# A change to a kernel

A Trainium2 kernel in raw Bass. Each change is traced through the code before it is run; then its result is given, and at the end why.

## The inputs

The reference program's inputs, by name, type and shape:

~~~text
x: float32 [3125, 128]
src: int32 [103125]
dst: int32 [103125]
L0_gnn_Wl1: float32 [128, 128]
L0_gnn_bl1: float32 [128]
L0_gnn_Wr1: float32 [128, 128]
L0_gnn_Wl2: float32 [128, 128]
L0_gnn_bl2: float32 [128]
L0_gnn_Wr2: float32 [128, 128]
L1_gnn_W_self: float32 [128, 128]
L1_gnn_b_self: float32 [128]
L1_gnn_W_neigh: float32 [128, 128]
L1_gnn_b_neigh: float32 [128]
L2_gnn_W_neigh1: float32 [128, 128]
L2_gnn_W_self1: float32 [128, 128]
L2_gnn_b_self1: float32 [128]
L2_gnn_W_neigh2: float32 [128, 128]
L2_gnn_W_self2: float32 [128, 128]
L2_gnn_b_self2: float32 [128]
L2_gnn_W_neigh3: float32 [128, 128]
L2_gnn_W_self3: float32 [128, 128]
L2_gnn_b_self3: float32 [128]
L3_gnn_Wq: float32 [128, 128]
L3_gnn_bq: float32 [128]
L3_gnn_Wk: float32 [128, 128]
L3_gnn_bk: float32 [128]
L3_gnn_Wv: float32 [128, 128]
L3_gnn_bv: float32 [128]
L3_gnn_Wo: float32 [128, 128]
L3_gnn_bo: float32 [128]
L3_gnn_gamma1: float32 [128]
L3_gnn_beta1: float32 [128]
L3_gnn_gamma2: float32 [128]
L3_gnn_beta2: float32 [128]
~~~

## The kernel

This version passes the check below. Parts that the changes do not touch are left out, as marked.

~~~python
from contextlib import ExitStack
import concourse.bass as bass
from concourse import mybir
F32 = mybir.dt.float32
BF16 = mybir.dt.bfloat16
I32 = mybir.dt.int32
ALU = mybir.AluOpType
ACT = mybir.ActivationFunctionType
AX = mybir.AxisListType
ENG = mybir.EngineType
P = 128
N = 3125
E = 103125
D = 128
H = 8
DH = D // H
NT = -(-N // P)
NP = NT * P
NA = 3136
CR = 7
NC = P * CR
WP = 12
UB = 8
GB = 4
TB = -(-(-(-E // P)) // (2 * UB))
GC = 4
# ... lines 27 to 38 left out
EARLY = 20
PAD_DST = 4096
# ... lines 41 to 47 left out
LAG = {0: (0, 1, 0, 2), 1: (0, 1, 0, 1), 2: (1, 2, 3, 3), 3: (1, 2, 0, 2), 4: (0, 0, 0, 1), 5: (0, 0, 0, 1), 6: (0, 1, 0, 1)}
# ... lines 49 to 55 left out
class Num:
    def __init__(self, c, k=None, m=2):
        self.c, self.k, self.m = c, k, m
    def __add__(self, n):
        return Num(self.c + n, self.k, self.m)
    def __sub__(self, n):
        return self + -n
    def value(self, scale=1):
        return self.c * scale if self.k is None else self.k * (self.m * scale) + self.c * scale
    def slot(self, n=2):
        return self.c % n
    def count(self, engine, sem, held=None):
        if self.c > 0:
            engine.wait_ge(sem, self.value())
            if held is not None:
                engine.sem_inc(held, 1)
    def landed(self, engine, sems, held=None):
        if self.c >= 0:
            n = len(sems)
            turn = (self.c // n + 1) * 16
            engine.wait_ge(sems[self.slot(n)], turn if self.k is None else self.k * (self.m // n * 16) + turn)
            if held is not None:
                engine.sem_inc(held, 1)
class Chain:
    def __init__(self, engine, sem):
        self.engine, self.sem, self.steps, self.turned = engine, sem, 0, 0
# ... lines 82 to 89 left out
    def step(self, ins):
        self.start(ins)
        self.settle()
# ... lines 93 to 102 left out
        before = chain.steps
# ... lines 104 to 112 left out
        before = chain.steps
# ... lines 114 to 128 left out
def rows(tensor, dt):
    return tensor[bass.ds(dt.value(P), P), :]
ALL = tuple(range(PASSES))
def program(nc, t):
    with ExitStack() as ctx:
# ... lines 134 to 136 left out
        v.base = dram("window_starts", (NC,), I32)
# ... lines 138 to 144 left out
        v.ident = ctx.enter_context(nc.sbuf_tensor("ident", [P, P], F32))
# ... lines 146 to 148 left out
        v.odd = ctx.enter_context(nc.sbuf_tensor("odd_edges", [1, 1], I32))
        v.bases = ctx.enter_context(nc.sbuf_tensor("group_bases", [1, LEAD + NG + 4], I32))
        v.iota = ctx.enter_context(nc.sbuf_tensor("iota_f", [P, P], F32))
        v.lane = ctx.enter_context(nc.sbuf_tensor("lane_f", [P, 1], F32))
        counts = ctx.enter_context(nc.sbuf_tensor("counts", [P, NT * NA + D], BF16))
        build_counts(nc, t, v, counts)
        odd = nc.values_load(v.odd[0:1, 0:1], min_val=0, max_val=1,
                             skip_runtime_bounds_check_because="a maximum of comparisons")
        with nc.If(odd < 1):
            dense_layers(nc, t, v, counts)
            attention(nc, t, v, counts)
        with nc.Else():
            dense_layers(nc, t, v, counts, by_edge=True)
            attention_by_edge(nc, t, v, counts)
class Room:
    def __init__(self, whole, start=0):
        self.whole, self.at = whole, start
    def take(self, name, shape, dt=F32):
# ... lines 167 to 172 left out
        assert self.at <= NT * NA + D, name
        piece = piece if dt == BF16 else piece.bitcast(dt)
        names = "abcd"[:len(shape) - 1]
        return piece.rearrange(f"p ({' '.join(names)}) -> p {' '.join(names)}", **dict(zip(names[1:], shape[2:])))
def phase(nc, stack, tag="", clear=False):
    handles = []
    def sb(name, shape, dt=F32):
        return stack.enter_context(nc.sbuf_tensor(name + tag, shape, dt))
    def ps(name, n):
        return [stack.enter_context(nc.psum_tensor(f"{name}{i}{tag}", [P, 512], F32)) for i in range(n)]
    def sem(name):
        if not clear:
            return stack.enter_context(nc.semaphore(name + tag))
        handles.append(nc.alloc_semaphore(name + tag))
        return handles[-1]
    if clear:
        def zero():
            nc.clear_and_free_semaphores(handles)
            nc.all_engine_barrier()
        stack.callback(zero)
    return sb, ps, sem
def build_counts(nc, t, v, counts):
    SB = 2 * GB
    KW = NT * WP
    MID = KW // 2
    with ExitStack() as ctx:
        sb, ps, sem = phase(nc, ctx, "_build", clear=True)
        dst_rows = sb("dst_rows", [P, CR, P], I32)
        dst_cols = sb("dst_cols", [P, NC], I32)
        src_cols = sb("src_cols", [P, NC], I32)
        start_f = sb("start_f", [P, CR])
        start_i = sb("start_i", [P, CR], I32)
        starts = sb("starts", [P, NC], I32)
        src_tile = sb("src_tile", [P, NC], I32)
        src_low = sb("src_low", [P, NC], I32)
        RINGED = SB * P
        key_low = sb("key_low", [P, RINGED + NC])
        key, low = key_low[:, 0:NC], key_low[:, RINGED:RINGED + NC]
# ... lines 211 to 221 stand in the diff
        square = key_low[:, :].bitcast(BF16)[:, 0:2 * SB * P].rearrange("p (g s n) -> p g s n", g=2, s=SB)
        STREAM = TB * UB
# ... lines 224 to 229 stand in the diff
        col_base = sb("col_base", [P, NC], I32)
        row_rel = src_low[:, NC // 2:NC].bitcast(BF16).rearrange("p (g e) -> p g e", g=CR)
        col_rel = col_base[:, :].bitcast(F32)
        base_row = sb("group_first", [1, LEAD + NG + 4], I32)
        gap = sb("gap", [1, NG])
        gap_flag = sb("gap_flag", [1, 2])
        worst_row = src_low[0:1, 0:P].bitcast(F32)
        place = iota_b[:, MID:MID + P]
        cols = counts[:, 0:NT * NA].rearrange("p (t n) -> p t n", n=NA)
        rows_in, cols_in, starts_out, starts_in = sem("rows_in"), sem("cols_in"), sem("starts_out"), sem("starts_in")
        consts, start_ready, keys_ready = sem("consts"), sem("start_ready"), sem("keys_ready")
        right_ready, mm_done, column_sums = sem("right_ready"), sem("mm_done"), sem("column_sums")
        diff_ready, squares_ready, left_ready = sem("diff_ready"), sem("squares_ready"), sem("left_ready")
# ... lines 243 to 248 stand in the diff
        def _(sp):
            sp.dma_start(dst_rows[:, :, :], t["dst_rows"].rearrange("p (g e) -> p g e", g=CR)).then_inc(rows_in, 16)
            sp.dma_start(dst_cols[:, :], t["dst_cols"]).then_inc(cols_in, 16)
            sp.dma_start(src_cols[:, :], t["src_cols"]).then_inc(cols_in, 16)
            for n, shift in enumerate((0, 1, DEG)):
                sp.dma_start(flat[:, n, :], t["dst_flat"][shift:shift + P * NC].rearrange("(p i) -> p i", p=P)).then_inc(flat_in, 16)
            sp.dma_start(row_base[:, :], t["chunk_first"].rearrange("(p g) -> p g", g=CR)).then_inc(bases_in, 16)
            sp.dma_start(col_base[:, :], t["chunk_first"].partition_broadcast(P)).then_inc(bases_in, 16)
            sp.dma_start(base_row[:, :], t["group_first"].rearrange("(a n) -> a n", a=1)).then_inc(bases_in, 16)
            sp.wait_ge(start_ready, 1)
# ... lines 259 to 264 stand in the diff
            sp.wait_ge(rel_out, 32)
# ... lines 266 to 285 stand in the diff
                lows = low_b[:, 0:2 * STREAM].rearrange("p (h m) -> p h m", h=2)[:, :, bass.ds(g.value(GB), BY_POOL)]
# ... lines 287 to 302 stand in the diff
            dve.wait_ge(cols_in, 32)
            chain.step(nc.vector.tensor_scalar(src_tile[:, :], src_cols[:, :], 7, None, ALU.arith_shift_right))
            chain.step(nc.vector.tensor_scalar(src_low[:, :], src_cols[:, :], P - 1, None, ALU.bitwise_and))
            chain.step(nc.vector.tensor_copy(low[:, :], src_low[:, :]))
            dve.wait_ge(bases_in, 48)
            chain.step(nc.vector.tensor_scalar(row_base[:, :], row_base[:, :], float(LASTBASE), None, ALU.min))
            chain.step(nc.vector.tensor_scalar(col_base[:, :], col_base[:, :], float(LASTBASE), None, ALU.min))
            chain.step(nc.vector.tensor_scalar(v.bases[:, :], base_row[:, :], float(LASTBASE), None, ALU.min))
            nc.vector.tensor_tensor(row_rel[:, :, :], dst_rows[:, :, :], row_base[:, :].unsqueeze(2).to_broadcast([P, CR, P]),
                                    ALU.subtract).then_inc(rel_ready, 1)
            nc.vector.tensor_tensor(col_rel[:, :], dst_cols[:, :], col_base[:, :], ALU.subtract).then_inc(rel_ready, 1)
            chain.step(nc.vector.tensor_tensor(gap[:, :], v.bases[:, LEAD + 1:LEAD + NG + 1], v.bases[:, LEAD:LEAD + NG], ALU.subtract))
            chain.step(nc.vector.tensor_reduce(gap_flag[:, 0:1], gap[:, :], AX.X, ALU.max))
            chain.step(nc.vector.tensor_scalar(gap_flag[:, 0:1], gap_flag[:, 0:1], float(P), None, ALU.is_gt))
            chain.step(nc.vector.tensor_scalar(gap_flag[:, 1:2], v.bases[:, LEAD + NG - 1:LEAD + NG], float(LASTBASE), None, ALU.is_lt))
            chain.step(nc.vector.tensor_tensor(gap_flag[:, 0:1], gap_flag[:, 0:1], gap_flag[:, 1:2], ALU.max))
            dve.wait_ge(rel_ready, 2)
            dve.wait_ge(starts_in, 16)
            pairs = [a[:, :].rearrange("p (c n) -> p c n", n=2) for a in (pair_rel, dst_cols, starts)]
            for n in range(2):
                chain.step(nc.vector.tensor_tensor(pairs[0][:, :, n:n + 1], pairs[1][:, :, n:n + 1], pairs[2][:, :, 0:1], ALU.subtract))
            chain.step(nc.vector.scalar_tensor_tensor(key[:, :], src_tile[:, :], float(WP), pair_rel[:, :], ALU.mult, ALU.add))
            chain.step(nc.vector.tensor_copy(low_b, low[:, :]))
            nc.vector.tensor_scalar(key_b, key[:, :], float(-MID), None, ALU.add).then_inc(keys_ready, 1)
            dve.wait_ge(keys_ready, 1)
            dve.wait_ge(consts, 1)
            dve.wait_ge(flat_in, 48)
# ... lines 330 to 351 stand in the diff
                                        keys.unsqueeze(2).to_broadcast([P, 2, KW, 4]), ALU.is_equal).then_inc(right_ready, 1)
            def turn(k, last=False):
# ... lines 354 to 377 stand in the diff
                (g - 1).count(act, left_ready)
                both = square[:, g.slot(), :, :].rearrange("p (h c) n -> p h (c n)", h=2)
                for h in range(2):
                    chunk = bass.ds(g.value(GB) + h * STREAM + BY_POOL, 1)
                    nc.scalar.activation(both[:, h, BY_POOL * P:GB * P], place, ACT.Square, bias=low[:, chunk],
# ... lines 383 to 387 left out
            def one_hot(g):
                act.wait_ge(squares_ready, g.value(3) + 3)
                if g.c > 1:
                    act.wait_ge(mm_done, (g - 1).value(GB))
                nc.scalar.activation(left[g.slot()][:, :, :], square[:, g.slot(), :, :], ACT.Relu, bias=one[:, :],
                                     scale=-1.0).then_inc(left_ready, 1)
            def step(g):
                two_squares(g + 1)
                one_hot(g)
                other_squares(g + 1)
            two_squares(Num(0))
            other_squares(Num(0))
            for j in range(UB // GB):
                step(Num(j))
            with act.Fori(0, TB - 2) as k:
                for j in range(UB // GB):
                    step(Num(UB // GB + j, k, UB // GB))
            step(Num(UB // GB * TB - 2))
# ... lines 406 to 415 stand in the diff
                    (g + 1).count(pe, left_ready)
                    for i in range(GB):
                        for c in (i // 2 * 2, i // 2 * 2 + 1):
# ... lines 419 to 424 stand in the diff
        sb, ps, sem = phase(nc, ctx, "_by_edge" if by_edge else "", clear=by_edge)
        def sems(name, n=2):
            return [sem(f"{name}{i}") for i in range(n)]
        y3 = [sb("y_parts0", [P, NT, YW + 2], BF16), sb("y_parts1", [P, NT, YW], BF16)]
        weights = [sb(f"weights{i}", [P, 2 * D]) for i in range(2)]
# ... lines 430 to 435 left out
        one = sb("one_f", [P, 1])
# ... lines 437 to 456 left out
        consts = sem("pass_consts")
# ... lines 458 to 466 left out
        z_in = counts[:, 0:4 * (YW + H)].bitcast(F32).rearrange("p (a n) -> p a n", a=2)
# ... lines 468 to 481 left out
        def sync_passes(sp, passes):
            def load_weights(p):
                for n, name in enumerate(WEIGHTS[p]):
                    sp.dma_start(weights[p % 2][:, n * D:n * D + D], t[name]).then_inc(w_in[p % 2], 16)
                for n, name in enumerate(BIASES[p]):
# ... lines 487 to 555 left out
                def step(dt):
                    load_next(p, dt)
                    stage(lambda d: store_x(p, d), dt, LAG[p][0] + 1)
                    stage(lambda d: store_h(p, d), dt, LAG[p][1] + 1)
                    stage(lambda d: store(p, d), dt, min(LAG[p][3] + 2, PEELED - 1))
                    stage(lambda d: store_queries(p, d), dt, PEELED - 1)
# ... lines 562 to 564 left out
            for sem_, n in ((s_st, nth(ALL, 6, Num(NT - 1))), (x_st, nth(X_OUT, 6, Num(NT - 1))), (h_st, Num(NT - 1)),
# ... lines 566 to 568 left out
        def pool_passes(pool, passes):
            chain = pool_chain
            if 0 in passes:
# ... lines 572 to 574 left out
                nc.gpsimd.memset(inv_root[:, :], -0.5).then_inc(consts, 1)
                pool.wait_ge(consts, 1)
            if by_edge:
                chain.step(nc.gpsimd.memset(z_in[:, :, :], 0.0))
                nc.gpsimd.memset(one[:, :], 1.0).then_inc(z_zeroed, 1)
# ... lines 580 to 602 left out
            def self_term(p, dt):
# ... lines 604 to 606 left out
                nc.gpsimd.tensor_tensor(s_out[:, n.slot(), 0:D], ys[:, n.slot(), D:2 * D], bias[p % 2][:, 0:D],
                                        ALU.add).then_inc(s_ready, 1)
            for p in passes:
                weights_landed(pool, p)
                if p == 2:
                    nc.gpsimd.tensor_tensor(bias[0][:, 0:D], bias[0][:, 0:D], bias[0][:, D:2 * D], ALU.add).then_inc(bias_summed, 1)
                    pool.wait_ge(bias_summed, 1)
                def step(dt):
                    new_x, norm, _, last = LAG[p]
                    if p < 6:
                        stage(lambda d: self_term(p, d), dt, last + 1)
                    stage(lambda d: h_norm(p, d), dt, norm)
                    stage(lambda d: deviation(p, d), dt, new_x)
                    stage(lambda d: sum_norm(p, d), dt, 0)
                over_tiles(chain, step, LAG[p][3] + 1)
        def tensor_passes(pe, passes):
            chain = pe_chain
            pe.wait_ge(consts, 1)
            def transpose(p, dt):
# ... lines 626 to 628 left out
                nc.tensor.transpose(t_bank[n.slot()][:, 0:P], h[:, n.slot(), :], v.ident[:, :]).then_inc(t_done, 1)
# ... lines 630 to 671 left out
            def neighbour_sum(p, dt):
                k = nth(S_IN, p, dt)
                begun = dt.k is None and dt.c < AHEAD
                if by_edge:
                    (k - (AHEAD - 1)).count(pe, z_read)
                    half = (k.c // 2 + 1) * 32
                    pe.wait_ge(z_ld[k.slot()], half if k.k is None else k.k * (k.m // 2 * 32) + half)
# ... lines 679 to 690 left out
                first = EARLY if begun else 0
# ... lines 692 to 705 left out
                def step(dt):
                    if p and (dt.k is not None or dt.c < NT):
                        neighbour_sum(p, dt)
                        return
                    filling = dt.k is None and NT <= dt.c and 0 < p < 6 and not by_edge
                    if filling and dt.c == NT:
                        begin(p + 1, FILL[p][0])
                    stage(lambda d: transpose(p, d), dt, TURNED[p])
                    if filling:
                        begin(p + 1, FILL[p][1])
                    stage(lambda d: products(p, d), dt, TURNED[p])
                    if filling:
                        begin(p + 1, FILL[p][2])
                    if p == 0 and not by_edge:
                        stage(source_for_first_tiles, dt, PEELED - 1)
# ... lines 721 to 725 left out
        def scalar_passes(act, passes):
            chain = act_chain
            act.wait_ge(consts, 1)
# ... lines 729 to 732 left out
            def turned(p, dt):
# ... lines 734 to 736 left out
                nc.scalar.activation(hT[:, n.slot(), :], t_bank[n.slot()][:, 0:P], ACT.Copy).then_inc(hT_ready, 1)
            def second(p, dt):
                n = nth(ALL, p, dt)
                if p < 6:
# ... lines 741 to 744 left out
                    nc.scalar.activation(y3[p % 2][:, bass.ds(dt.value(), 1), 0:D].rearrange("p a d -> p (a d)"),
                                         ys[:, n.slot(), 0:D], ACT.Copy).then_inc(ys_ready, 1)
            def query_part(p, dt):
                if p == 6:
# ... lines 749 to 753 left out
                    nc.scalar.activation(q_part[:, dt.slot(), 0:D], qkv[:, dt.slot(), 2 * D:3 * D], ACT.Copy,
                                         scale=float(DH) ** -0.5).then_inc(part_ready, 1)
# ... lines 756 to 793 left out
            def logs(p, dt):
                n = nth(ALL, p, dt)
                if p == 2:
                    (nth(SCALED, p, dt) + 1).count(act, clip_ready)
                    chain.step(nc.scalar.activation(col(n, LOG1), col(n, CLIP), ACT.Ln, bias=one[:, :]))
                    nc.scalar.activation(col(n, LOG2), col(n, CLIP), ACT.Ln, bias=one[:, :], scale=-1.0).then_inc(fn_ready, 1)
            def log_map(p, dt):
                n = nth(ALL, p, dt)
                h_out = h[:, n.slot(), :]
                if p == 2:
                    (dt + 1).count(act, fac_ready)
                    nc.scalar.activation(h_out, plain[:, n.slot(), :], ACT.Copy, scale=col(n, FAC)).then_inc(h_ready, 1)
            for p in passes:
                def step(dt):
                    new_x, norm, log, last = LAG[p]
                    if p in (0, 6):
                        stage(lambda d: turned(p, d), dt, TURNED[p])
                    stage(lambda d: log_map(p, d), dt, log)
                    if norm:
                        stage(lambda d: next_h(p, d), dt, norm)
                    stage(lambda d: tanh(p, d), dt, new_x)
                    if p not in (0, 6):
                        stage(lambda d: turned(p, d), dt, TURNED[p])
                    stage(lambda d: second(p, d), dt, last)
                    stage(lambda d: sum_squares(p, d), dt, 0)
                    stage(lambda d: logs(p, d), dt, norm)
                    if p == 6:
                        stage(lambda d: query_part(p, d), dt, last + 2)
                    if not norm:
                        stage(lambda d: next_h(p, d), dt, norm)
                over_tiles(chain, step, LAG[p][3] + 2 * (p == 6))
        def vector_passes(dve, passes):
# ... lines 826 to 828 left out
            def new_out(p, dt):
                n = nth(ALL, p, dt)
                this = out[:, n.slot(), :]
                if p:
# ... lines 833 to 840 left out
                    nc.vector.tensor_reduce(z_sum[:, :], z[:, 0:YW].rearrange("p (k d) -> p d k", k=PARTS), AX.X,
                                            ALU.add).then_inc(z_read, 1)
# ... lines 843 to 846 left out
                    nc.vector.scalar_tensor_tensor(this, z_sum[:, :], inv_now, s_in[:, k.slot(), :], ALU.mult,
                                                   ALU.add).then_inc(out_ready, 1)
            def new_x(p, dt):
# ... lines 850 to 855 left out
                if p:
# ... lines 857 to 867 left out
                    if p == 6:
                        nc.vector.tensor_tensor(x_now, this, x_now, ALU.add).then_inc(x_ready, 1)
                    else:
                        nc.vector.scalar_tensor_tensor(x_now, this, col(n, FAC), x_now, ALU.mult, ALU.add).then_inc(x_ready, 1)
# ... lines 872 to 877 left out
            def norm_bias(p, dt):
# ... lines 879 to 882 left out
                nc.vector.tensor_scalar(col(n, NB), col(n, MV.start), col(n, RSTD), -1.0, ALU.mult, ALU.mult).then_inc(nb_ready, 1)
# ... lines 884 to 890 left out
            def log_factor(p, dt):
                n = nth(ALL, p, dt)
                if p == 2:
                    (nth(SCALED, p, dt) + 1).count(dve, fn_ready)
                    chain.step(nc.vector.tensor_tensor(col(n, LOG1), col(n, LOG1), col(n, LOG2), ALU.subtract))
                    nc.vector.tensor_scalar(col(n, FAC), col(n, LOG1), 0.5, col(n, RMAX), ALU.mult, ALU.mult).then_inc(fac_ready, 1)
# ... lines 897 to 910 left out
            def biased(p, dt):
# ... lines 912 to 917 left out
                nc.vector.tensor_tensor(qkv[:, dt.slot(), 2 * D:3 * D], d_bank[n.slot()][:, 2 * D:3 * D], bq, ALU.add).then_inc(qkv_ready, 1)
            for p in passes:
# ... lines 920 to 922 left out
                def step(dt):
                    x, norm, log, last = LAG[p]
                    stage(lambda d: log_factor(p, d), dt, log)
                    if norm > x:
                        stage(lambda d: norm_bias(p, d), dt, norm)
                    if x:
                        stage(lambda d: new_x(p, d), dt, x)
                    stage(lambda d: new_out(p, d), dt, 0)
                    stage(lambda d: log_argument(p, d), dt, norm)
                    if not x:
                        stage(lambda d: new_x(p, d), dt, x)
                    stage(lambda d: second(p, d), dt, last + 1 + 2 * (p == 6))
                    if p == 6:
                        stage(lambda d: biased(p, d), dt, last + 1)
# ... lines 937 to 951 left out
def attention(nc, t, v, counts):
    RG = GS
# ... lines 954 to 957 left out
    with ExitStack() as ctx:
        room = Room(counts)
        sb, ps, sem = phase(nc, ctx)
# ... lines 961 to 993 left out
        consts = sem("a_consts")
# ... lines 995 to 1009 left out
        def over_steps(step, chain=None, per_turn=0):
            for i in range(PAIR):
                step(*steps_from(i))
            def turn(k):
                for i in range(PAIR):
                    step(*steps_from(PAIR + i, k))
# ... lines 1016 to 1023 left out
        def _(sp):
            sp.dma_start(src_cols[:, :], t["src_cols"]).then_inc(src_ld, 16)
            sp.dma_start(first_wide[:, :], t["group_first"].partition_broadcast(P)).then_inc(cols_ld, 16)
            def bases(pair, k=None):
                at = pair * 2 if k is None else k * 2 + pair * 2
                _, regs = nc.values_load_multi_w_load_instructions(
                    v.bases[0:1, bass.ds(at, 5)], engines=(ENG.SP,), min_val=0, max_val=LASTBASE,
                    skip_runtime_bounds_check_because="bounded above by the min, below by the node numbers")
                return regs
            def load_wide(g):
                (g - 1).count(sp, spread_ready, held)
                sp.dma_start(rel_wide[:, g.slot(), :], v.rel_rows[bass.ds(g.value(GE), GE)].partition_broadcast(P)).then_inc(
                    wide_ld[g.slot()], 16)
            def load_queries(g, base):
# ... lines 1038 to 1040 left out
                sp.dma_start(queries[:, g.slot(), :], v.query_parts[bass.ds(base, P), :]).then_inc(q_ld[g.slot()], 16)
            def load_h(g, base):
                (g - 1).count(sp, h1_ready, held)
                sp.dma_start(h_in[:, g.slot(), :], v.h[bass.ds(base, P), :]).then_inc(h_ld[g.slot()], 16)
            def load_x(g, base):
                (g - 1).count(sp, res_ready, held)
                sp.dma_start(x_in[:, g.slot(), :], v.x[2][bass.ds(base, P), :]).then_inc(x_ld[g.slot()], 16)
            def store(g, base):
# ... lines 1049 to 1052 left out
                sp.dma_start(t["out"][bass.ds(base, P), :], res[:, g.slot(), :]).then_inc(out_st, 16)
            def turn(g, regs, i):
                if group(g + 1):
                    load_wide(g + 1)
                    load_queries(g + 1, regs[i + 3])
                if group(g):
                    load_h(g, regs[i + 2])
                if group(g - 2):
                    store(g - 2, regs[i])
                if group(g):
                    load_x(g, regs[i + 2])
# ... lines 1064 to 1084 left out
        def _(pool):
            nc.gpsimd.memset(total[:, 1, :], 0.0).then_inc(consts, 1)
            nc.gpsimd.memset(ones_row[:, :], 1.0).then_inc(consts, 1)
            nc.gpsimd.memset(eps[:, :], EPS_LN).then_inc(consts, 1)
            def step(s, g, j):
                if sub(s):
                    (s + 1).count(pool, index_ready, held)
                    (s - (RG - 1)).count(pool, msg_done, held)
                    (s - (LEAD_OF_GATHERS - 1)).count(pool, prod_done, held)
                    for c in range(GC):
                        nc.gpsimd.indirect_dma_start(rows_kv[:, j, c, :], None, v.kv,
                                                     bass.IndirectOffsetOnAxis(index[:, j, c:c + 1], 0)).then_inc(gathered[j], 16)
            turn, turns = over_steps(step)
# ... lines 1098 to 1101 left out
        def _(act):
            chain = Chain(act, act_steps)
            act.wait_ge(src_ld, 16)
            def stage_index(s, j):
                nc.scalar.activation(index[:, j, :], src_cols[:, bass.ds(s.value(GC), GC)], ACT.Copy).then_inc(index_ready, 1)
            for j in range(RG - 1):
                stage_index(Num(j), j)
            act.wait_ge(consts, 3)
# ... lines 1110 to 1114 left out
            def step(s, g, j):
                if sub(s):
                    (s + 1).count(act, clip_done)
                    (s - 2).count(act, agg_done)
                    nc.scalar.activation(msg[:, s.slot(3), :, D:TW], clipped[:, s.slot(), :].rearrange("p (c h) -> p c h", c=GC),
                                         ACT.Exp).then_inc(exp_done, 1)
                if sub(s):
                    (s + 1).count(act, turned)
                    nc.scalar.activation(pick[:, s.slot(3), :, :], p_bank[s.slot()][:, :].rearrange("p (c n) -> p c n", c=GC),
                                         ACT.Copy).then_inc(pick_done, 1)
                if sub(s + (RG - 1)):
                    stage_index(s + (RG - 1), (j - 1) % RG)
                g1, g2 = g - 1, g - 2
                if j == 0 and group(g2):
                    (g2 + 1).count(act, t_done)
                    g2.count(act, c_done)
                    nc.scalar.activation(n2T[:, :], t_bank[:, 0:P], ACT.Identity, bias=beta2[:, :], scale=gamma2[:, :]).then_inc(n2T_ready, 1)
                if j == 2 and group(g1):
                    (g1 + 1).count(act, acc_done)
                    (g1 - 1).count(act, h1_ready)
                    nc.scalar.activation(total[:, g1.slot(), :], acc_bank[g1.slot()][:, 0:TW], ACT.Copy).then_inc(total_ready, 1)
                if j == 3 and group(g1):
                    rstd(g1, 0, var1, rstd1)
                if j == 4 and group(g1):
                    rstd(g1, 1, var2, rstd2)
# ... lines 1140 to 1142 left out
        def _(pe):
            pe.wait_ge(consts, 3)
            pe.wait_ge(eye_ready, 1)
            pe.wait_ge(w_ld, 96)
            def step(s, g, j):
# ... lines 1148 to 1182 left out
                if j == 0 and group(g2):
                    (g2 + 1).count(pe, n2_ready)
                    g2.count(pe, n2T_ready)
                    nc.tensor.transpose(t_bank[:, 0:P], n2[:, :], v.ident[:, :]).then_inc(t_done, 1)
# ... lines 1187 to 1191 left out
            turn, turns = over_steps(step)
# ... lines 1193 to 1196 left out
        def _(dve):
            chain = Chain(dve, dve_steps)
            dve.wait_ge(cols_ld, 16)
            nc.vector.tensor_copy(eye[:, :], v.ident[:, :]).then_inc(eye_ready, 1)
# ... lines 1201 to 1203 left out
            def spread_queries(g):
# ... lines 1205 to 1207 left out
                nc.vector.tensor_scalar(spread[:, g.slot(), :], rel_wide[:, g.slot(), :], v.lane[:, :], None,
                                        ALU.is_equal).then_inc(spread_ready, 1)
            def shift_nodes(g):
                (g - 1).count(dve, acc_done)
                nc.vector.tensor_scalar(shift[:, g.slot(), :], v.iota[:, :], shift_col[:, bass.ds(g.value(), 1)], None,
                                        ALU.is_equal).then_inc(shift_ready, 1)
            def attended(g):
# ... lines 1215 to 1221 left out
                nc.vector.tensor_tensor(h1[:, :], h1[:, :], h_in[:, g.slot(), :], ALU.add).then_inc(h1_ready, 1)
# ... lines 1223 to 1249 left out
            def result(g):
# ... lines 1251 to 1255 left out
                nc.vector.tensor_tensor(res[:, g.slot(), :], out_sum[:, :], x_in[:, g.slot(), :], ALU.add).then_inc(res_ready, 1)
            spread_queries(Num(0))
            dve.wait_ge(w_ld, 96)
            def step(s, g, j):
                s1 = s - 1
                if sub(s):
                    turn = (s.c // RG + 1) * 16 * GC
                    dve.wait_ge(gathered[j], turn if s.k is None else s.k * (PAIR // RG * 16 * GC) + turn)
                    (s + 1).count(dve, q_done)
                    nc.vector.tensor_tensor(prod[:, :].rearrange("p (c d) -> p c d", c=GC), q_bank[s.slot()][:, :].rearrange("p (c d) -> p c d", c=GC),
                                            rows_kv[:, j, :, 0:D], ALU.mult).then_inc(prod_done, 1)
                    (s + 1).count(dve, prod_done)
                    nc.vector.tensor_reduce(score[:, s.slot(), :], prod[:, :].rearrange("p (n d) -> p n d", d=DH), AX.X,
                                            ALU.add).then_inc(sum_done, 1)
                if sub(s1):
                    (s1 + 1).count(dve, exp_done)
                    wide = msg[:, s1.slot(3), :, :]
                    nc.vector.tensor_tensor(wide[:, :, 0:D].rearrange("p c (h d) -> p c h d", h=H),
                                            rows_kv[:, (j - 1) % RG, :, D:2 * D].rearrange("p c (h d) -> p c h d", h=H),
                                            wide[:, :, D:TW].unsqueeze(3).to_broadcast([P, GC, H, DH]), ALU.mult).then_inc(msg_done, 1)
                if sub(s):
                    (s + 1).count(dve, sum_done)
                    nc.vector.tensor_scalar(clipped[:, s.slot(), :], score[:, s.slot(), :], -5.0, 5.0, ALU.max, ALU.min).then_inc(clip_done, 1)
                g1, g2 = g - 1, g - 2
                if j == 1 and group(g + 1):
                    spread_queries(g + 1)
                if j == 0 and group(g):
                    shift_nodes(g)
                if j == 3 and group(g1):
                    attended(g1)
                if j == 4 and group(g1):
                    first_norm(g1)
                if j == 5 and group(g1):
                    second_norm(g1)
                if j == 2 and group(g2):
                    result(g2)
            over_steps(step, chain, 2 * 15)
            tail(step)
def add_by_edge(nc, t, v, sb, stack, tag, bank, table=None):
    attend = table is None
    _, _, sem = phase(nc, stack, f"_ge{tag}", clear=True)
    width = 2 * D if attend else YW
    dt = F32 if attend else BF16
    src_cols, dst_cols, low_cols = sb("src", [P, NC], I32), sb("dst", [P, NC], I32), sb("low", [P, NC], I32)
# ... lines 1300 to 1307 left out
    same, before = sb("same", [P, P], dt), sb("before", [P, P])
# ... lines 1309 to 1313 left out
    cols_in, consts, low_ready, zeroed, tables_ready, landed, row_in, staged = (sem(n) for n in ("cols_in", "consts", "low_ready", "zeroed", "tables_ready", "landed", "row_in", "staged"))
# ... lines 1315 to 1324 left out
    with nc.Block() as block:
        @block.sync
        def _(sp):
            sp.dma_start(src_cols[:, :], t["src_cols"]).then_inc(cols_in, 16)
            sp.dma_start(dst_cols[:, :], t["dst_cols"]).then_inc(cols_in, 16)
            sp.wait_ge(consts, 1)
# ... lines 1331 to 1335 left out
            def chunk(k):
                chunk_before(sp, k)
                sp.sem_inc(held, 1)
                sp.dma_start(dst_row[:, :], t["dst_flat"][bass.ds(k * P, P)].partition_broadcast(P)).then_inc(row_in, 16)
# ... lines 1340 to 1342 left out
        def _(pool):
# ... lines 1344 to 1347 left out
            nc.gpsimd.affine_select(out=lower[:, :], in_=ones[:, :], compare_op=ALU.is_gt, fill=0.0, base=0,
                                    pattern=[[-1, P]], channel_multiplier=1).then_inc(consts, 1)
            pool.wait_ge(tables_ready, 1)
            def chunk(k):
                pool.wait_ge(staged, k + 1)
                pool.sem_inc(held, 1)
                nc.gpsimd.indirect_dma_start(rows_in[:, :], None, v.kv if attend else v.y_table,
                                             bass.IndirectOffsetOnAxis(index[:, 0:1], 0)).then_inc(got, 16)
                nc.gpsimd.indirect_dma_start(old[:, :], None, v.totals, bass.IndirectOffsetOnAxis(index[:, 1:2], 0)).then_inc(got, 16)
                if attend:
                    nc.gpsimd.indirect_dma_start(q_rows[:, :], None, v.q_table,
                                                 bass.IndirectOffsetOnAxis(index[:, 1:2], 0)).then_inc(got, 16)
# ... lines 1360 to 1365 left out
        def _(act):
            act.wait_ge(cols_in, 32)
            act.wait_ge(low_ready, 1)
            def chunk(k):
                chunk_before(act, k)
                nc.scalar.activation(index[:, 0:1], src_cols[:, bass.ds(k, 1)], ACT.Copy).then_inc(held, 1)
                nc.scalar.activation(index[:, 1:2], low_cols[:, bass.ds(k, 1)], ACT.Copy).then_inc(staged, 1)
# ... lines 1373 to 1377 left out
        def _(pe):
# ... lines 1379 to 1387 left out
        def _(dve):
# ... lines 1389 to 1391 left out
            nc.vector.tensor_copy(dst_f[:, :], dst_cols[:, :]).then_inc(low_ready, 1)
            dve.wait_ge(low_ready, 1)
            dve.wait_ge(consts, 1)
            def chunk(k):
# ... lines 1396 to 1402 left out
                if attend:
# ... lines 1404 to 1409 left out
                    nc.vector.tensor_tensor(msg[:, 0:D].rearrange("p (h d) -> p h d", h=H),
                                            rows_in[:, D:2 * D].rearrange("p (h d) -> p h d", h=H),
                                            msg[:, D:TW].unsqueeze(2).to_broadcast([P, H, DH]), ALU.mult).then_inc(msg_ready, 1)
# ... lines 1413 to 1428 left out
def attention_by_edge(nc, t, v, work):
    with ExitStack() as ctx:
# ... lines 1431 to 1435 left out
        with ExitStack() as edge:
# ... lines 1437 to 1440 left out
            with nc.Block() as block:
                @block.sync
                def _(sp):
# ... lines 1444 to 1449 left out
                def _(dve):
# ... lines 1451 to 1455 left out
                def _(pe):
# ... lines 1457 to 1461 left out
                def _(act):
# ... lines 1463 to 1467 left out
def finish(nc, t, v, sums, tag=""):
    with ExitStack() as ctx:
        sb, ps, sem = phase(nc, ctx, tag)
# ... lines 1471 to 1490 left out
        w_in, consts = sem("f_w_in"), sem("f_consts")
# ... lines 1492 to 1500 left out
        def _(sp):
# ... lines 1502 to 1513 left out
            def step(dt):
                stage(load_h, dt, 0)
                stage(load_x, dt, 1)
                stage(store, dt, LAST)
# ... lines 1518 to 1522 left out
        def _(pool):
# ... lines 1524 to 1528 left out
            def deviation(i):
                def one(dt):
# ... lines 1531 to 1546 left out
            def step(dt):
                stage(deviation(0), dt, FIRST)
                stage(scale, dt, SECOND + 1)
                stage(result, dt, LAST)
                stage(deviation(1), dt, SECOND)
            over_tiles(chain, step, LAST)
        @block.tensor
        def _(pe):
# ... lines 1555 to 1570 left out
            def step(dt):
                stage(transpose_values, dt, 0)
                stage(transpose_normed, dt, SECOND + 1)
                stage(product, dt, SECOND + 1)
            over_tiles(Chain(pe, sp_steps), step, LAST)
        @block.scalar
        def _(act):
# ... lines 1578 to 1585 left out
            def step(dt):
                stage(relu, dt, LAST)
                stage(copy, dt, SECOND + 1)
            over_tiles(Chain(act, act_steps), step, LAST)
        @block.vector
        def _(dve):
            chain = Chain(dve, dve_steps)
            dve.wait_ge(w_in, 16 * 6)
            def step(dt):
                values, first, second, third, last = (dt - lag for lag in range(5))
# ... lines 1596 to 1681 left out
~~~

## The check

Each version is built for the chip and then run in the instruction-level simulator with its race detector on. The run must end, and the outputs must be finite and agree with the reference within bounds. A version can fail by a data race, a semaphore race, a deadlock, NaN or inf, wrong values, a read of memory that it has not written, or a refusal by the build. The simulator fills memory that was never written with NaN and refuses most reads of bytes that still belong to an earlier tile.

## Change 1, to the kernel above

~~~diff
--- before.py
+++ after.py
@@ -211,11 +211,11 @@
         BY_POOL = GB - 1
         pair_rel = dst_rows[:, :, :].rearrange("p g e -> p (g e)").bitcast(F32)
         iota_b = sb("iota_b", [P, KW], BF16)
-        one = sb("one", [P, 1])
+        one, zero = sb("one", [P, 1]), sb("zero", [P, 1])
         iota_wide = sb("iota_wide", [P, KW, 4], BF16)
         left = [src_tile[:, 0:SB * P // 2].bitcast(BF16).rearrange("p (s n) -> p s n", s=SB), sb("left", [P, SB, P], BF16)]
         share = ps("share", 2 * GB)
-        flag_bank = share[2 * GB - 1]
+        flag_row = share[2 * GB - 1][:, KW:KW + P]
         flat = sb("flat", [P, 3, NC], I32)
         right = (flat[:, :, :].rearrange("p a n -> p (a n)").bitcast(BF16)[:, 0:2 * GB * 2 * KW]
                  .rearrange("p (g h n c) -> p g h n c", g=2, h=2, c=4))
@@ -224,6 +224,10 @@
         key_b = src_cols[:, :].bitcast(BF16)[:, 0:NC]
         low_b = src_cols[:, :].bitcast(BF16)[:, NC:2 * NC]
         test = sb("test", [P, 2, NC], BF16)
+        words, ends = counts[:, :].bitcast(F32), (0, 3584, 6144, 22272, (NT * NA + D) // 2)
+        zeros_dve, zeros_copied, zeros_act, zeros_pool = (words[:, a:b] for a, b in zip(ends, ends[1:]))
+        is_edge, col_over, pair_over = dst_cols[:, :].bitcast(F32), test[:, 1, :], pair_rel
+        MID_TURN, FLAG_TURN = 12, 20
         iota_i = test[:, 0, 0:2 * KW].bitcast(I32)
         worst = sb("worst", [P, 4])
         row_base = sb("row_base", [P, CR], I32)
@@ -243,6 +247,9 @@
         dve_steps, pool_steps = sem("dve_steps"), sem("pool_steps")
         flat_in, worst_ready, flag_done = sem("flat_in"), sem("worst_ready"), sem("flag_done")
         bases_in, rel_ready, rel_out = sem("bases_in"), sem("rel_ready"), sem("rel_out")
+        zero_ready, first_zeroed, act_zeroed, zero_copied = (
+            sem(n) for n in ("zero_ready", "first_zeroed", "act_zeroed", "zero_copied"))
+        ident_ready, flat_tested, all_tested = sem("ident_ready"), sem("flat_tested"), sem("all_tested")
         held = sem("held")
         block = ctx.enter_context(nc.Block())
         @block.sync
@@ -259,6 +266,8 @@
             sp.dma_start(v.base.rearrange("(p g) -> p g", g=CR), start_i[:, :]).then_inc(starts_out, 16)
             sp.wait_ge(starts_out, 16)
             sp.dma_start(starts[:, :], v.base.partition_broadcast(P)).then_inc(starts_in, 16)
+            sp.wait_ge(first_zeroed, 1)
+            sp.dma_start(zeros_copied, zeros_dve[:, 0:ends[2] - ends[1]]).then_inc(zero_copied, 16)
             sp.wait_ge(rel_ready, 2)
             sp.dma_start(v.rel_rows.rearrange("(p e) -> p e", p=P), src_low[:, NC // 2:NC].bitcast(BF16)).then_inc(rel_out, 16)
             sp.dma_start(v.rel_cols, col_rel[:, :]).then_inc(rel_out, 16)
@@ -266,20 +275,35 @@
         @block.gpsimd
         def _(pool):
             chain = Chain(pool, pool_steps)
+            nc.gpsimd.memset(zero[:, :], 0.0).then_inc(zero_ready, 1)
             chain.step(nc.gpsimd.iota(iota_i[:, :], [[1, KW]], base=-MID, channel_multiplier=0))
             chain.step(nc.gpsimd.tensor_copy(iota_b[:, :], iota_i[:, :]))
             chain.step(nc.gpsimd.tensor_copy(iota_wide[:, :, :], iota_b[:, :].unsqueeze(2).to_broadcast([P, KW, 4])))
-            chain.step(nc.gpsimd.memset(one[:, :], 1.0))
-            chain.step(nc.gpsimd.memset(v.ident[:, :], 0.0))
-            nc.gpsimd.affine_select(out=v.ident[:, :], in_=v.ident[:, :], compare_op=ALU.not_equal, fill=1.0,
-                                    base=0, pattern=[[-1, P]], channel_multiplier=1).then_inc(consts, 1)
-            half = (NT * NA + D) // 2
-            nc.gpsimd.memset(counts[:, 0:half].bitcast(F32), 0.0).then_inc(column_sums, 2)
-            chain.step(nc.gpsimd.iota(v.iota[:, :].bitcast(I32), [[1, P]], base=0, channel_multiplier=0))
-            chain.step(nc.gpsimd.tensor_copy(v.iota[:, :], v.iota[:, :].bitcast(I32)))
-            chain.step(nc.gpsimd.iota(v.lane[:, :].bitcast(I32), [[1, 1]], base=0, channel_multiplier=1))
-            chain.step(nc.gpsimd.tensor_copy(v.lane[:, :], v.lane[:, :].bitcast(I32)))
+            nc.gpsimd.memset(one[:, :], 1.0).then_inc(consts, 1)
+            nc.gpsimd.memset(zeros_pool, 0.0).then_inc(column_sums, 2)
             pool.wait_ge(keys_ready, 1)
+            def make_ident():
+                chain.step(nc.gpsimd.memset(v.ident[:, :], 0.0))
+                nc.gpsimd.affine_select(out=v.ident[:, :], in_=v.ident[:, :], compare_op=ALU.not_equal, fill=1.0,
+                                        base=0, pattern=[[-1, P]], channel_multiplier=1).then_inc(ident_ready, 1)
+            def make_lanes():
+                chain.step(nc.gpsimd.iota(v.iota[:, :].bitcast(I32), [[1, P]], base=0, channel_multiplier=0))
+                chain.step(nc.gpsimd.tensor_copy(v.iota[:, :], v.iota[:, :].bitcast(I32)))
+                chain.step(nc.gpsimd.iota(v.lane[:, :].bitcast(I32), [[1, 1]], base=0, channel_multiplier=1))
+                chain.step(nc.gpsimd.tensor_copy(v.lane[:, :], v.lane[:, :].bitcast(I32)))
+            def mark_edges():
+                chain.step(nc.gpsimd.tensor_scalar(is_edge, dst_cols[:, :], float(PAD_DST), None, ALU.is_lt))
+            def nodes_over():
+                chain.step(nc.gpsimd.tensor_scalar(col_over, col_rel[:, :], float(P), None, ALU.is_ge))
+            def pairs_over():
+                chain.step(nc.gpsimd.tensor_scalar(pair_over[:, :], pair_rel[:, :], float(WP), None, ALU.is_ge))
+            def either_over():
+                chain.step(nc.gpsimd.tensor_tensor(col_over, col_over, pair_over[:, :], ALU.add))
+            def edges_over():
+                chain.step(nc.gpsimd.tensor_tensor(col_over, col_over, is_edge, ALU.mult))
+            def any_fails():
+                pool.wait_ge(flat_tested, 1)
+                nc.gpsimd.tensor_tensor(test[:, 0, :], test[:, 0, :], col_over, ALU.add).then_inc(all_tested, 1)
             def differences(g):
                 g.count(pool, right_ready)
                 (g - 1).count(pool, left_ready)
@@ -287,16 +311,18 @@
                 nc.gpsimd.tensor_tensor(square[:, g.slot(), :, :].rearrange("p (h c) n -> p h c n", h=2)[:, :, 0:BY_POOL, :],
                                         place.unsqueeze(1).unsqueeze(1).to_broadcast([P, 2, BY_POOL, P]),
                                         lows.unsqueeze(3).to_broadcast([P, 2, BY_POOL, P]), ALU.subtract).then_inc(diff_ready, 1)
-            for j in range(UB // GB):
-                differences(Num(j))
-            with pool.Fori(0, TB - 1) as k:
+            for g in range(2):
+                differences(Num(g))
+            for g, between in enumerate((make_ident, make_lanes, mark_edges, nodes_over, pairs_over, either_over, edges_over, any_fails)):
+                differences(Num(2 + g))
+                between()
+            with pool.Fori(0, TB - 5) as k:
                 for j in range(UB // GB):
-                    differences(Num(UB // GB + j, k, UB // GB))
+                    differences(Num(5 * UB // GB + j, k, UB // GB))
         @block.vector
         def _(dve):
             chain = Chain(dve, dve_steps)
-            half = (NT * NA + D) // 2
-            chain.step(nc.vector.memset(counts[:, half:2 * half].bitcast(F32), 0.0))
+            nc.vector.memset(zeros_dve, 0.0).then_inc(first_zeroed, 1)
             dve.wait_ge(rows_in, 16)
             chain.step(nc.vector.tensor_reduce(start_f[:, :], dst_rows[:, :, :], AX.X, ALU.min))
             nc.vector.tensor_scalar(start_i[:, :], start_f[:, :], float(NA - WP), None, ALU.min).then_inc(start_ready, 1)
@@ -330,22 +356,19 @@
             here, after, far = (flat[:, n, :] for n in range(3))
             fails, more = test[:, 0, :], test[:, 1, :]
             chain.step(nc.vector.tensor_tensor(fails, after, here, ALU.is_lt))
-            chain.step(nc.vector.tensor_tensor(more, far, here, ALU.is_equal))
-            chain.step(nc.vector.scalar_tensor_tensor(more, here, float(PAD_DST), more, ALU.is_lt, ALU.mult))
-            chain.step(nc.vector.tensor_tensor(fails, fails, more, ALU.max))
-            chain.step(nc.vector.tensor_scalar(more, col_rel[:, :], float(P), None, ALU.is_ge))
-            chain.step(nc.vector.scalar_tensor_tensor(more, dst_cols[:, :], float(PAD_DST), more, ALU.is_lt, ALU.mult))
-            chain.step(nc.vector.tensor_tensor(fails, fails, more, ALU.max))
-            chain.step(nc.vector.tensor_scalar(more, pair_rel[:, :], float(WP), None, ALU.is_ge))
-            chain.step(nc.vector.scalar_tensor_tensor(more, dst_cols[:, :], float(PAD_DST), more, ALU.is_lt, ALU.mult))
-            chain.step(nc.vector.tensor_tensor(fails, fails, more, ALU.max))
-            chain.step(nc.vector.tensor_reduce(worst[:, 0:1], fails, AX.X, ALU.max))
-            chain.step(nc.vector.tensor_copy(worst[:, 1:2], worst[:, 0:1]))
-            nc.vector.tensor_copy(worst[:, 2:4], worst[:, 0:2]).then_inc(worst_ready, 1)
-            dve.wait_ge(flag_done, 1)
-            chain.step(nc.vector.tensor_copy(worst_row[:, :], flag_bank[0:1, 0:P]))
-            chain.step(nc.vector.tensor_reduce(worst[0:1, 0:1], worst_row[:, :], AX.X, ALU.max))
-            chain.step(nc.vector.tensor_tensor(v.odd[:, :], worst[0:1, 0:1], gap_flag[:, 0:1], ALU.max))
+            chain.step(nc.vector.scalar_tensor_tensor(more, far, float(PAD_DST - 1), here, ALU.min, ALU.is_equal))
+            nc.vector.tensor_tensor(fails, fails, more, ALU.max).then_inc(flat_tested, 1)
+            dve.wait_ge(flat_tested, 1)
+            def gather_fails():
+                dve.wait_ge(all_tested, 1)
+                chain.step(nc.vector.tensor_reduce(worst[:, 0:1], fails, AX.X, ALU.max))
+                chain.step(nc.vector.tensor_copy(worst[:, 1:2], worst[:, 0:1]))
+                nc.vector.tensor_copy(worst[:, 2:4], worst[:, 0:2]).then_inc(worst_ready, 1)
+            def set_flag():
+                dve.wait_ge(flag_done, 1)
+                chain.step(nc.vector.tensor_copy(worst_row[:, :], flag_row[0:1, :]))
+                chain.step(nc.vector.tensor_reduce(worst[0:1, 0:1], worst_row[:, :], AX.X, ALU.max))
+                chain.step(nc.vector.scalar_tensor_tensor(v.odd[:, :], worst[0:1, 0:1], 1.0, gap_flag[:, 0:1], ALU.min, ALU.max))
             def sides(g):
                 keys = key_b[:, 0:2 * STREAM].rearrange("p (h m) -> p h m", h=2)[:, :, bass.ds(g.value(GB), GB)]
                 nc.vector.tensor_tensor(right[:, g.slot(), :, :, :], iota_wide[:, :, :].unsqueeze(1).to_broadcast([P, 2, KW, 4]),
@@ -354,24 +377,34 @@
                 for j in range(UB // GB):
                     if not (last and j == UB // GB - 1):
                         sides(Num(j + 1, k, UB // GB))
-                    if j == 0:
-                        pair_starts = starts[0:1, 0:2 * STREAM].rearrange("a (h m two) -> a h m two", h=2, two=2)
-                        _, first = nc.values_load_multi_w_load_instructions(
-                            pair_starts[:, :, bass.ds(k * (UB // 2), UB // 2), 0], engines=(ENG.DVE,), min_val=0, max_val=NA - WP,
-                            skip_runtime_bounds_check_because="bounded above by the min, below by the node numbers")
+                    pair_starts = starts[0:1, 0:2 * STREAM].rearrange("a (h m two) -> a h m two", h=2, two=2)
+                    _, first = nc.values_load_multi_w_load_instructions(
+                        pair_starts[:, :, bass.ds(k * (UB // 2) + j * (GB // 2), GB // 2), 0], engines=(ENG.DVE,), min_val=0,
+                        max_val=NA - WP, skip_runtime_bounds_check_because="bounded above by the min, below by the node numbers")
                     for i in range(GB):
                         q = Num(GB * j + i, k, UB)
                         (q + 1).count(dve, mm_done)
                         (q + 1).count(dve, column_sums)
-                        window = cols[:, :, bass.ds(first[i % 2 * (UB // 2) + 2 * j + i // 2], WP)]
+                        window = cols[:, :, bass.ds(first[i % 2 * (GB // 2) + i // 2], WP)]
                         nc.vector.tensor_tensor(window, share[GB * j + i][:, 0:KW].rearrange("p (t w) -> p t w", w=WP), window,
                                                 ALU.add).then_inc(column_sums, 1)
             sides(Num(0))
-            with dve.Fori(0, TB - 1) as k:
+            dve.wait_ge(first_zeroed, 1)
+            dve.wait_ge(act_zeroed, 1)
+            dve.wait_ge(zero_copied, 16)
+            with dve.Fori(0, MID_TURN) as k:
+                turn(k)
+            gather_fails()
+            with dve.Fori(MID_TURN, FLAG_TURN) as k:
+                turn(k)
+            set_flag()
+            with dve.Fori(FLAG_TURN, TB - 1) as k:
                 turn(k)
             turn(TB - 1, True)
         @block.scalar
         def _(act):
+            act.wait_ge(zero_ready, 1)
+            nc.scalar.activation(zeros_act, zero[:, :].to_broadcast([P, ends[3] - ends[2]]), ACT.Copy).then_inc(act_zeroed, 1)
             act.wait_ge(consts, 1)
             act.wait_ge(keys_ready, 1)
             def two_squares(g):
@@ -406,10 +439,7 @@
             one_hot(Num(UB // GB * TB - 1))
         @block.tensor
         def _(pe):
-            pe.wait_ge(consts, 1)
-            pe.wait_ge(worst_ready, 1)
-            nc.tensor.matmul(flag_bank[0:4, 0:P], worst[:, :], v.ident[:, :], start=True, stop=True).then_inc(flag_done, 1)
-            with pe.Fori(0, TB) as k:
+            def turn(k):
                 for j in range(UB // GB):
                     g = Num(j, k, UB // GB)
                     pe.wait_ge(right_ready, g.value() + 1)
@@ -419,6 +449,13 @@
                             ins = nc.tensor.matmul(share[j * GB + i][:, 0:KW], left[j][:, i % 2 * GB + c, :], right[:, j, i % 2, :, c],
                                                    start=c % 2 == 0, stop=c % 2 == 1)
                         ins.then_inc(mm_done, 1)
+            with pe.Fori(0, MID_TURN + 2) as k:
+                turn(k)
+            pe.wait_ge(ident_ready, 1)
+            pe.wait_ge(worst_ready, 1)
+            nc.tensor.matmul(flag_row[0:4, :], worst[:, :], v.ident[:, :], start=True, stop=True).then_inc(flag_done, 1)
+            with pe.Fori(MID_TURN + 2, TB) as k:
+                turn(k)
 def dense_layers(nc, t, v, counts, by_edge=False):
     RING = 4
     with ExitStack() as ctx:
~~~

### Trace

1. The diff in order.
   - Names: `zero`; `flag_row = share[7][:, 300:428]` replaces `flag_bank`; `words` splits `counts` at words 0, 3584, 6144, 22272, 39264. `is_edge` aliases `dst_cols`, `col_over` aliases `test[:, 1]`, `pair_over` is `pair_rel`. Turn constants are 12 and 20.
   - Seven semaphores are added.
   - SP: a copy of zeros into `zeros_copied`.
   - Pool: `zero`, a smaller memset, identity and lane work moved between `differences` 2 to 9, and the flag tests moved here.
   - DVE: a smaller memset, a shorter test, `gather_fails` and `set_flag` between loops, and a register load per `j`.
   - ACT: a zero fill. PE: the flag matmul moves after 14 turns.

2. Constants: NT=25, NC=896, KW=300, MID=150. 103125/128 rounds up to 806, and 806/16 rounds up to TB=51. STREAM=408. `(NT * NA + D) // 2` = 78528/2 = 39264 words. The pieces are 3584, 2560, 16128 and 16992 words, which sum to 39264, so `counts` is covered without gap or overlap.

3. Is every piece zeroed before the first window update? `zeros_dve` increments `first_zeroed`. SP waits for that and copies words 0 to 2559 into 3584 to 6143, 10240 contiguous bytes per partition, adding 16 to `zero_copied`. ACT waits `zero_ready`, then `act_zeroed` rises. DVE waits all three before its loops. The pool piece adds 2 to `column_sums`, and q=0 waits for at least 1, which only that memset can supply by then. The copy's source also stays intact until `zero_copied` reaches 16. All four are ordered.

4. The ACT fill reads `zero` `[P,1]` with step 0 over 16128 elements, below ScalarE's 64K SBUF free-dimension limit, and writes fp32 to SBUF. The pool memsets and tests touch only SBUF. Operands are legal.

5. `consts` now follows `memset(one)`, issued after chained steps for `iota_i`, `iota_b` and `iota_wide`. DVE overwrites `test[:, 0]` (old `iota_i`) only after `wait_ge(consts, 1)`. PE lost its `consts` wait, but its matmuls wait `right_ready` and `left_ready`, and the identity has `ident_ready`.

6. Pool trip counts: `differences` 0, 1, then 2 to 9, then `Num(10+j, k, 2)` for k=0..45, giving 10 to 101. That is 102 groups = 51*2. Slots alternate: c=10 gives 0, c=11 gives 1. No group is missed.

7. Could a pool test race DVE's use of the same bytes? `mark_edges` follows `differences(4)`, which waited `right_ready` >= 4. DVE passed `dve.wait_ge(flat_tested, 1)` before `sides(0)`, so its reads of `dst_cols`, `pair_rel`, `more` and `flat` are over. `nodes_over` writes `test[:, 1]` after `right_ready` >= 5. `pair_rel` was last read for `key`, before `keys_ready`. `any_fails` waits `flat_tested`, and DVE rereads `fails` only after `all_tested`. `right` overwrites `flat` only from `sides(0)` onward, after the wait. Pool steps among themselves use the chain.

8. Arithmetic. `min(far, 4095) == here` is true exactly where far equals here below 4096; far=4096 with here=4095 would need a node numbered 4095, and nodes stop at 3124. `col_over` becomes 0, 1 or 2, masked by `is_edge`; fails reaches at most 3, exact in bf16. `set_flag` clamps with min 1.0 before the max with `gap_flag`, so `values_load` stays within its 0..1 bound.

9. Register load: per `j` it takes 2 entries for each of 2 halves, at k*4+j*2. For k=0, j=0, i=0..3 select indices 0, 2, 1, 3, namely (h0,m0), (h1,m0), (h0,m1), (h1,m1). The old indexing with 4 per half gives the same picks. Last trip: k=50, j=1 takes 202 and 203, and m runs to 204. In bounds.

10. DVE turns: 0..11, 12..19, 20..49, then 50. PE: 0..13, then 14..50. Each adds 8 `mm_done` per turn. Does the flag handshake deadlock? DVE turns 0..11 need `mm_done` up to 96, from PE turns 0..11. Pool gives `all_tested` after group 9. `worst_ready` follows, and `set_flag` comes after DVE turn 19. PE sits after turn 13 waiting for `worst_ready`; `gather_fails` needs nothing from that point of PE. DVE turns 12 and 13 use q up to 111, already issued. No cycle.

11. PSUM reuse: PE has no `column_sums` wait, so its guard is `right_ready`. Group 27 waits 28, given by `sides(27)` at the start of DVE turn 13. VectorE's queue is strict FIFO, so that follows the q=103 read of `share[7]`. The steady loop keeps its old order.

12. The flag matmul writes `share[7]` columns 300..427 on quadrant 0 right after q=111 is written in columns 0..299. Is it ordered with DVE's read of q=111? DVE waits `mm_done` >= 112, raised before the flag matmul; the matmul waits only `ident_ready` and `worst_ready`, the latter raised before DVE turn 12. No semaphore orders the pair. The bytes are disjoint, the bank is the same. The Trainium skill's PSUM page warns that a TensorE write and a VectorE read collide on one bank and quadrant in the same cycle, even at disjoint columns.

13. Can they coincide in time? Group 27 is released once `sides(27)` ends. DVE must then do four window additions, `sides(28)` (2400 elements), and q=108, 109, 110 before q=111. PE has eight 300-column matmuls and the small flag one, if `left` is ready. If `left` for group 27 is late, DVE waits at q=108, and three 300-element PSUM additions (each roughly 0.4 µs) still separate it from q=111, against six matmuls plus the flag. The margin is narrow there but PE leads. Only a detector judging by missing order at bank granularity would object.

14. Does the flag value survive? PE turns 14 to 19 write only columns 0..299 of `share[7]`; `start` clears bits, not data. `set_flag` reads after q=159 is done (`mm_done` >= 160). PE may then run group 40 on banks 0..3; group 41 needs `sides(41)`, issued after `set_flag`. That read is ordered. The flag matmul's own clearing hits a finished q=111 group, and q=119 starts afresh.

15. `worst_row` uses the first 128 words of `src_low`, last read for `low`; `row_rel` starts at word 448. The semaphores are new and come from `sem`, cleared at the end. SBUF grows by one small tile; the total cannot be formed.

16. Weighing: zeroing, aliases, counts and the handshake close by named waits. The riskiest new access is the flag matmul in `share[7]` beside the q=111 read. Disjoint columns from `[:, KW:KW + P]` keep data apart, and the work DVE has before q=111 keeps the accesses apart in time, but no wait does. The forecast is a pass, with a bank conflict as the main alternative.

Verdict before the run: it passes the check (chance of passing: 66 in 100).

### Result

The version failed with a data race.

~~~text
PsumBankConflict: PSUM bank conflict (core 0): DVE READ(share7_build) and the earlier PE WRITE(share7_build) both use PSUM bank 7, partitions 0-31, and nothing orders them: the earlier instruction is PE instruction #225 and engine DVE is only synchronized with PE instructions through #224.
Prior Instruction I-830 :  PE Matmult wait:S[worst_ready_build]>=1 out=[dt.float32@share7_build_set+300:[[512, 4], [1, 128]]] in=[dt.float32@ident_set:[[128, 128], [1, 128]], dt.float32@worst_build_set:[[4, 128], [1, 4]]] start_tensor_calc=True stop_tensor_calc=True tile_size=(128, 32) tile_position=(0, 0)  update:S[flag_done_build]++1
Current Instruction I-476 : DVE TensorTensor out=[dt.bfloat16@counts_set:R[DVE_tmp_479][[78528, 128], [3136, 25], [1, 12]]] in=[dt.float32@share7_build_set:[[512, 128], [1, 300]], dt.bfloat16@counts_set:R[DVE_tmp_479][[78528, 128], [3136, 25], [1, 12]]] op=AluOpType.add  update:S[column_sums_build]++1
~~~

## Trying a fix

Step 12 found this fault. The message's share7 is share[7]: PE instruction #225 writes flag_row at word 300, the DVE TensorTensor reads words 0 to 299, and DVE is synchronized only through #224. PE needs the column_sums increment of q=111, 2 + 8 * 14 = 114, before writing.

~~~diff
--- before.py
+++ after.py
@@ -452,4 +452,5 @@
             with pe.Fori(0, MID_TURN + 2) as k:
                 turn(k)
+            pe.wait_ge(column_sums, 2 + UB * (MID_TURN + 2))
             pe.wait_ge(ident_ready, 1)
             pe.wait_ge(worst_ready, 1)
~~~

The count 114 needs Pool's 2 and the window additions through q=111, so the flag matmul follows that read; q=119 is read after a later mm_done. DVE reaches q=111 with 112 matmul completions already supplied, so no cycle forms. Later column_sums increments follow the counted ones in DVE order. The remaining risk is a hidden fault, mainly the flag read after start clears bank bits, or a moved Pool test. No space is added. Chance of passing: 85 in 100.

The patched version passed the check.

The pass confirms that `pe.wait_ge(column_sums, 2 + UB * (MID_TURN + 2))` orders the reported pair; the patched version was not run on a chip. It cures the fault with the read's own increment. It gives up one overlap: PE's group 28 matmuls, which `sides(28)` would release before the window additions of q=108 to q=111, now stand behind the flag matmul, which waits for q=111.

## Why change 1 failed

The deciding rule, in the check's message and on the Trainium skill's PSUM page, goes by bank and quadrant, not by address. Before the change PE ran the flag matmul ahead of its loop, and DVE passed `dve.wait_ge(flag_done, 1)` before its own. On a chip, accesses that overlap in time raise `PSUM_COLLISION` and mostly read wrong data; whether these would overlap was not tried.

The trace in hindsight. Step 12 found the exact pair and wrote "No semaphore orders the pair". Step 13 then set it aside on estimated durations, "The margin is narrow there but PE leads", and step 16 forecast a pass. That let unequal times stand in for a wait, although the check has a race detector and the page's rule is to guard PSUM by bank × quadrant with a semaphore.

Step 10 is also imprecise. It calls the matmuls up to q=111 "already issued", but PE needs `sides(25)` and `sides(26)` from DVE turn 12 and `sides(27)` from DVE turn 13. Since `worst_ready` rises before turn 12, PE does not stall for it at the flag matmul. The conclusion of no cycle stands, and the patched version keeps it: DVE can finish q=111 without anything that PE issues from the flag matmul on.

To carry over. When a PE write moves into a running loop and shares a PSUM bank and quadrant with another engine's reads or writes, find a semaphore wait ordering it against the last such access before it and the next one after it, even at disjoint columns. Do not close a missing wait with estimated times.
